# A change to a kernel

A Trainium2 kernel in raw Bass. Each change is traced through the code before it is run; then its result is given, and at the end why.

## The inputs

From the reference program:

~~~python
kernel_name = 'mk_gnn_resnorm_d1_gnn_r8_07de26'
~~~

The reference program's inputs, by name, type and shape:

~~~text
x: float32 [12500, 64]
src: int32 [400000]
dst: int32 [400000]
L0_gnn_w_lin: float32 [64, 64]
L0_gnn_b_lin: float32 [64]
L0_gnn_enc_in_w: float32 [64, 192]
L0_gnn_enc_in_b: float32 [192]
L0_gnn_enc_out_w: float32 [64, 64]
L0_gnn_enc_out_b: float32 [64]
L0_gnn_enc_ff_w: float32 [64, 64]
L0_gnn_enc_ff_b: float32 [64]
L0_gnn_pma_lin_w: float32 [64, 64]
L0_gnn_pma_lin_b: float32 [64]
L0_gnn_pma_seed: float32 [1, 64]
L0_gnn_pma_in_w: float32 [64, 192]
L0_gnn_pma_in_b: float32 [192]
L0_gnn_pma_out_w: float32 [64, 64]
L0_gnn_pma_out_b: float32 [64]
L0_gnn_pma_ff_w: float32 [64, 64]
L0_gnn_pma_ff_b: float32 [64]
L0_gnn_dec_in_w: float32 [64, 192]
L0_gnn_dec_in_b: float32 [192]
L0_gnn_dec_out_w: float32 [64, 64]
L0_gnn_dec_out_b: float32 [64]
L0_gnn_dec_ff_w: float32 [64, 64]
L0_gnn_dec_ff_b: float32 [64]
~~~

## The kernel

This version passes the check below. Parts that the changes do not touch are left out, as marked.

~~~python
from contextlib import ExitStack
import concourse.bass as bass
from concourse import mybir
ALU = mybir.AluOpType
ACT = mybir.ActivationFunctionType
F32 = mybir.dt.float32
I32 = mybir.dt.int32
BF16 = mybir.dt.bfloat16
AX_X = mybir.AxisListType.X
P = 128
D = 64
DEG = 32
QUADS = P // DEG
OCT = 8
PAIRS = OCT // 2
OCTS_PER_IT = P // (QUADS * OCT)
RING = 8
MASKED = -3.0e38
FLT_MAX = 3.4028234663852886e38
EPS = 1e-5
SAMPLES = 1250
SAMPLE_TILES = 10
ROW = 3 * D
CHUNK = 4
STAGED = 16
DIRECT = 4
DIRECT_BUFFER = (0, 1, 0, 2)
PERIOD = 16
L_SCORES = 1
L_SOFTMAX = 2
L_NORM = 3
L_ATTEND = 4
L_H2 = 4
L_FF = 4
L_PMA = 4
L_BACK = 5
L_MASK2 = 8
L_SEED = 8
L_SEED_T = 9
L_WEIGHTS = 10
L_POOL = 11
L_DEC1 = 12
L_DEC2 = 13
L_OUT = 14
L_Y = 15
AT_SEARCH = -6
AT_STRETCH = -8
AT_ROWS = -16
class Step:
    def __init__(self, group, at, octets):
        self.group, self.at, self.looped, self.octets = group, at, not isinstance(group, int), octets
    def octet(self, lag):
        n = self.group * PERIOD + (self.at - lag)
        return n if self.looped else min(n, self.octets)
    def batch(self, lag):
        return self.group * (PERIOD // 2) + (self.at - lag) // 2
    def iteration(self, lag):
        return self.group * (PERIOD // 4) + (self.at - lag) // 4
    def round(self, lag):
        return self.group * (PERIOD // RING) + (self.at - lag) // RING
    def slot(self, lag, n):
        return (self.at - lag) % n
    def has(self, lag):
        return self.looped or 0 <= self.at - lag < self.octets
    def has_batch(self, lag):
        return (self.at - lag) % 2 == 0 and (self.looped or 0 <= self.at - lag < self.octets)
    def has_even(self, lag):
        return self.has_iteration(lag) and (self.at - lag) // 4 % 2 == 0
    def has_odd(self, lag):
        return self.has_iteration(lag) and (self.at - lag) // 4 % 2 == 1
    def has_iteration(self, lag):
        return (self.at - lag) % 4 == 0 and (self.looped or 0 <= self.at - lag < self.octets)
def wait(eng, sem, count):
    if isinstance(count, int) and count <= 0:
        return
    eng.wait_ge(sem, count)
def wait_apart(eng, sem, count, passed):
    if isinstance(count, int) and count <= 0:
        return
    eng.wait_ge(sem, count)
    if not isinstance(count, int):
        eng.sem_inc(passed, 1)
def gnn_kernel(nc, a, out):
    x, src, dst = a["x"], a["src"], a["dst"]
    w = {k[len("L0_gnn_"):]: v for k, v in a.items() if k.startswith("L0_gnn_")}
    N, E = x.shape[0], src.shape[0]
    ITS = -(-N // P)
    NPAD = ITS * P
    LAST = N - (ITS - 1) * P
    FULL = ITS - 1
    CHUNKS = -(-ITS // CHUNK)
    OCTETS = -(-N // (QUADS * OCT))
    STRIDE = E // SAMPLES
    WIN = STRIDE + DEG
    assert x.shape[1] == D and SAMPLES * STRIDE == E and STRIDE % DEG == 0 and WIN < 512 and ITS % 2 == 0
    SAMPLE_ROWS = SAMPLES // SAMPLE_TILES
    assert (SAMPLES - 1) // 16 * 16 == SAMPLES - 2 and ITS - (CHUNKS - 1) * CHUNK == 2 and CHUNKS > STAGED
    assert STAGED * CHUNK * ROW == RING * OCT * ROW
    BITS = 9
    def tiles_of(octet):
        if not isinstance(octet, int):
            return OCT
        return min(max(-(-N // QUADS) - octet * OCT, 0), OCT)
    LOOP_FROM = L_Y + 1
    GROUPS = (OCTETS - LOOP_FROM) // PERIOD - 1
    LOOP_TO = LOOP_FROM + PERIOD * GROUPS
    END = OCTETS + L_Y
    EARLY = (LOOP_TO - 1 - L_Y) // OCTS_PER_IT + 1
    NORM_PARTS = 7
    PARTS = [(EARLY * i // NORM_PARTS, EARLY * (i + 1) // NORM_PARTS) for i in range(NORM_PARTS)] + [(EARLY, ITS)]
    assert LOOP_TO + 1 + 2 * NORM_PARTS < END
    with ExitStack() as ctx:
        def sb(name, shape, dt=F32):
            return ctx.enter_context(nc.sbuf_tensor(name, shape, dt))
        def sem(name):
            return ctx.enter_context(nc.semaphore(name))
        win_table = nc.dram_tensor("win_table", (SAMPLES, 2 * WIN), I32).ap()
        table = nc.dram_tensor("node_table", (N, ROW), F32).ap()
# ... lines 119 to 122 left out
        h2 = sb("h2", [P, 2, 512])
        xb = sb("xb", [P, 2, 512])
# ... lines 125 to 129 left out
        top = sb("top", [P, 16])
# ... lines 131 to 133 left out
        count_turned = sb("count_turned", [P, DEG])
# ... lines 135 to 157 left out
        quad_of = sb("quad_of", [P, QUADS])
# ... lines 159 to 178 left out
        COLS = ["b_lin", "ff_b", "pma_b", "seed", "bq2", "bk2", "bv2", "bo2", "bff2", "bv3", "bo3", "bff3",
                "qs", "b1", "b3", "c2", "bv1", "bo1", "bq1", "q_b"]
        col = {n: i for i, n in enumerate(COLS)}
        def c_(n, rows_=D):
            return cols[0:rows_, col[n]:col[n] + 1]
# ... lines 184 to 191 left out
        win_idx = sb("win_idx", [P, 2], I32)
        win_first = sb("win_first", [P, DIRECT])
        win_elem = sb("win_elem", [P, DIRECT], I32)
        windows = sb("windows", [P, 3, 2 * WIN + DEG], I32)
        odd_row = sb("odd_row", [P, 1])
        odd_idx = sb("odd_idx", [P, 1], I32)
        odd_turned = sb("odd_turned", [P, 2, DEG], I32)
        below = sb("below", [P, 1])
        below_i = sb("below_i", [P, 1], I32)
        upto = sb("upto", [P, 1])
        below_bits = sb("below_bits", [P, BITS], I32)
        bit_of = sb("bit_of", [P, BITS], I32)
        count = sb("count", [P, 2, 1])
        count_quad = sb("count_quad", [P, 2, QUADS])
        staged = gathered[:, :, :].rearrange("p s n -> p (s n)").rearrange("p (c n) -> p c n", c=STAGED)
        turned = qT[:, 0:2, 0:2 * P]
        ps = ctx.enter_context(nc.psum_tensor("ps", [P, 8, 512], F32))
        B_Q, B_HX, B_S, B_AV, B_FF, B_POOL, B_SEED = 0, 1, 2, 4, 5, 6, 7
        ps_scores = ps[:, B_S:B_S + 2, :].rearrange("p h n -> p (h n)").rearrange("p (h n) -> p h n", h=2)[:, :, 0:256]
        ps_slots = ps_scores.rearrange("p h (t j) -> p h t j", j=DEG)
        ps_iota = ps[:, B_S, 256:256 + DEG]
        ps_seed = ps[:, B_SEED, 0:P]
        ps_seedT = ps[:, B_POOL, P:2 * P]
        ps_fin = ps[:, B_POOL, 2 * P:3 * P]
        psf = ps[:, :, :].rearrange("p b n -> p (b n)")
        ps_samples = psf[:, 5 * 512:5 * 512 + SAMPLES]
# ... lines 218 to 252 left out
        bits_ok = sem("bits_ok")
        shifted = sem("shifted")
        count_ok = sem("count_ok")
# ... lines 256 to 265 left out
        ff_ps = sem("ff_ps")
        xb_sb = sem("xb_sb")
        pma_ps = sem("pma_ps")
# ... lines 269 to 273 left out
        s_sb = sem("s_sb")
        s_top = sem("s_top")
        s_diff = sem("s_diff")
# ... lines 277 to 312 left out
        def steps(eng, body):
            for t in range(LOOP_FROM):
                body(Step(0, t, OCTETS))
            with eng.Fori(0, GROUPS) as group:
                for k in range(PERIOD):
                    body(Step(group, LOOP_FROM + k, OCTETS))
            for t in range(LOOP_TO, END + 1):
                body(Step(0, t, OCTETS))
        WEIGHT_LOADS = []
        def vec(name, lo=0, hi=D):
            return w[name][lo:hi].rearrange("(n o) -> n o", o=1)
        def load(dst_ap, src_ap):
            WEIGHT_LOADS.append((dst_ap, src_ap))
        FIRST_LOADS = [(wlin[0:D, :], w["w_lin"]), (wraw, w["enc_in_w"]), (mats["enc_out"][:, :], w["enc_out_w"]),
# ... lines 327 to 352 left out
        DIAG_LOADS = [(ff_diag[0:D, 0:D], w["enc_ff_w"]), (ff_diag[D:P, D:P], w["enc_ff_w"]),
                      (pma_diag[0:D, 0:D], w["pma_lin_w"]), (pma_diag[D:P, D:P], w["pma_lin_w"])]
        ALL_WEIGHTS = 16 * (len(WEIGHT_LOADS) + len(DIAG_LOADS))
        POOL_CONSTS = 4
        X_PARTS = [(0, 12), (12, 32), (32, 52), (52, 76), (76, FULL)]
        def part_of(m):
            return sum(1 for lo, _ in X_PARTS if lo <= m) - 1 if m < FULL else len(X_PARTS)
        def by_partition(t):
            return t[0:FULL * P].rearrange("(p m) d -> p m d", m=FULL)
        @block.sync
        def _(sp):
# ... lines 364 to 386 left out
            for c, edges in enumerate((dst, src)):
# ... lines 388 to 390 left out
                sp.dma_start(win_table[whole:SAMPLES, c * WIN:(c + 1) * WIN],
                             bass.AP(tensor=edges.tensor, offset=whole * STRIDE, ap=[[E - WIN - whole * STRIDE, 2], [1, WIN]])
                             ).then_inc(table_in, 16)
            def odd_rows(b, count):
                wait_apart(sp, odd_turned_ready, count, sp_passed)
                for q in range(QUADS):
                    _, at = nc.values_load_multi_w_load_instructions(
                        odd_turned[DEG * q:DEG * q + 1, b, :], engines=(mybir.EngineType.SP,), min_val=0,
                        max_val=SAMPLES - 1, skip_runtime_bounds_check_because="a count of the samples, less one")
                    for j in range(DEG):
                        sp.dma_start(windows[DEG * q + j:DEG * q + j + 1, 1 + b, 0:2 * WIN],
                                     win_table[bass.ds(at[j], 1), :]).then_inc(odd_in[b][q], 16)
            sp.wait_ge(table_in, 64)
            with sp.Fori(0, (ITS - 6) // 4) as pair:
# ... lines 405 to 408 left out
            for part, (lo, end) in enumerate(PARTS):
                sp.wait_ge(normed, part + 1)
                hi = min(end, ITS - 1)
                sp.dma_start(by_partition(out)[:, lo:hi, :], rows[:, lo:hi, :]).then_inc(out_done, 16)
# ... lines 413 to 418 left out
        def _(pool):
# ... lines 420 to 423 left out
            pool.wait_ge(pool_zero, 1)
            def one_where_zero(view, pattern, base, mult=1):
                nc.gpsimd.affine_select(out=view, in_=view, compare_op=ALU.not_equal, fill=1.0, base=base,
                                        pattern=pattern, channel_multiplier=mult).then_inc(pool_cst, 1)
            one_where_zero(ident[:, :], [[-1, P]], 0)
            def gather_windows(even, at):
                wait_apart(pool, win_idx_ready, even - 1, pool_passed)
                pool.indirect_dma_start(
                    out=windows[:, 0, 0:2 * WIN], out_offset=None, in_=win_table,
                    in_offset=bass.IndirectOffsetOnAxis(ap=win_idx[:, at:at + 1], axis=0)).then_inc(win_in[0], 16)
            def gather_direct(u):
                pool.wait_ge(win_elem_ready, u + 1)
                for c, edges in enumerate((dst, src)):
                    pool.indirect_dma_start(
                        out=windows[:, DIRECT_BUFFER[u], c * WIN:(c + 1) * WIN], out_offset=None,
                        in_=edges.rearrange("(n o) -> n o", o=1),
                        in_offset=bass.IndirectOffsetOnAxis(ap=win_elem[:, u:u + 1], axis=0)).then_inc(win_in[DIRECT_BUFFER[u]], 16)
            for u in range(2):
                gather_direct(u)
            for i in range(len(tab_out)):
                stored = 2 if i == len(tab_out) - 1 else 8
                pool.wait_ge(tab_out[i], 16 * stored)
            def step(s):
                if not s.has(0):
                    return
                if not s.looped and s.at in (0, 4):
                    u = 2 + s.at // 4
                    pool.wait_ge(idx_ready, u - 1)
                    gather_direct(u)
                if s.has_even(AT_STRETCH) and (s.looped or s.at >= 8):
                    wait_apart(pool, idx_ready, s.iteration(AT_STRETCH) - 1, pool_passed)
                    if not s.looped and s.at == 8:
                        pool.wait_ge(table_in, 64)
                    gather_windows(s.round(AT_STRETCH), s.slot(AT_STRETCH, PERIOD) // RING)
                wait_apart(pool, av_ps, s.octet(RING - 1), pool_passed)
                if s.has_iteration(0):
                    wait_apart(pool, idx_ready, s.iteration(0) + 1, pool_passed)
                first = s.slot(0, PERIOD) * OCT
                for t in range(tiles_of(s.octet(0))):
                    pool.indirect_dma_start(
                        out=gathered[:, s.slot(0, RING), t * ROW:(t + 1) * ROW], out_offset=None, in_=table,
                        in_offset=bass.IndirectOffsetOnAxis(
                            ap=idx[:, first // DEG, first % DEG + t:first % DEG + t + 1], axis=0),
                    ).then_inc(g_in[s.slot(0, RING)], 16)
            steps(pool, step)
        @block.tensor
        def _(pe):
# ... lines 471 to 478 left out
            def both(t):
                return t.rearrange("p a b -> p (a b)")
# ... lines 481 to 489 left out
            def turn_x(c):
                last = min((c + 1) * CHUNK, ITS)
                for i in sorted({part_of(m) for m in range(c * CHUNK, last)}):
                    pe.wait_ge(x_in[i], 16)
                wait(pe, x_copied, c - 1)
                for k in range((last - c * CHUNK) // 2):
                    m = c * CHUNK + 2 * k
                    mm = pe.transpose(ps[:, c % 2, k * P:(k + 1) * P],
                                      rows[:, m:m + 2, :].rearrange("p m d -> p (m d)"), ident[:, :])
                mm.then_inc(x_turned, 1)
# ... lines 500 to 538 left out
            def turn(s, c, bank):
                for p in range(PAIRS):
                    lo = 2 * p * ROW + c
                    mm = pe.transpose(ps[:, bank, p * P:(p + 1) * P],
                                      gathered[:, s.slot(0, RING), lo:lo + 2 * ROW - 2:3], ident[:, :])
                return mm
            def step(s):
# ... lines 546 to 564 left out
                if s.has_iteration(L_WEIGHTS):
                    wait(pe, p2_norm, s.iteration(L_WEIGHTS) + 1)
                    pe.transpose(ps_seedT, scores2[:, :], ident[:, :]).then_inc(seedT_ps, 1)
                if s.has(L_BACK):
                    if s.has(1):
                        wait(pe, h_sb, s.octet(0))
                    else:
                        wait(pe, back_sb, s.octet(L_BACK))
                    wait(pe, xp_sb, s.octet(L_BACK - 1))
                    for p in range(PAIRS):
                        mm = pe.transpose(ps[:, B_HX, p * P:(p + 1) * P],
# ... lines 576 to 578 left out
                    if c == 0:
                        wait(pe, s2_sb, s.iteration(L_BACK))
                    for p in range(PAIRS):
                        mm = pe.matmul(ps_seed[DEG * c:DEG * c + DEG, :], seed_u[:, 6 - 2 * p:38 - 2 * p],
# ... lines 583 to 585 left out
                if s.has(L_FF):
                    wait(pe, xp_sb, s.octet(L_FF))
                    wait(pe, h2_sb, s.octet(L_FF - 1))
                    pe.matmul(ps[:, B_FF, :], ff_diag[:, :], h2[:, s.slot(L_FF, 2), :], start=True, stop=True
                              ).then_inc(ff_ps, 1)
                if s.has_iteration(L_POOL):
                    wait(pe, weights2_ok, s.iteration(L_POOL) + 1)
                    wait(pe, y_ok, s.iteration(L_POOL))
                    wait(pe, back_sb, s.octet(L_POOL - OCTS_PER_IT))
                    for c in range(OCTS_PER_IT):
                        mm = pe.matmul(ps[DEG * c:DEG * c + DEG, B_POOL, :],
# ... lines 597 to 603 left out
                if s.has_iteration(L_OUT):
                    if s.has_iteration(L_WEIGHTS):
                        wait(pe, weights2_ok, s.iteration(L_WEIGHTS) + 1)
                    fin_op(s, L_OUT, decr_ok, ps_fin[:, 0:D], decr, ident)
                if s.has(0):
                    wait(pe, q_sb, s.octet(0))
                    landed = tiles_of(s.octet(0))
                    if landed:
                        pe.wait_ge(g_in[s.slot(0, RING)], s.round(0) * (16 * OCT) + 16 * landed)
                    turn(s, 0, B_Q).then_inc(q_ps, 1)
                    if s.has(L_BACK):
                        wait(pe, back_sb, s.octet(L_BACK - 1))
                    else:
                        wait(pe, h_sb, s.octet(0))
                    turn(s, 1, B_HX).then_inc(h_ps, 1)
                if s.has(L_PMA):
                    wait(pe, xb_sb, s.octet(L_PMA - 1))
                    pe.matmul(ps[:, B_FF, :], pma_diag[:, :], xb[:, s.slot(L_PMA, 2), :], start=True, stop=True
                              ).then_inc(pma_ps, 1)
                if s.has_batch(L_SCORES):
                    wait(pe, p_norm, s.batch(L_SCORES))
                    wait(pe, q_sb, s.octet(L_SCORES - 2))
                    wait_apart(pe, h_sb, s.octet(L_SCORES - 2), pe_passed)
                    if s.has_iteration(L_SCORES):
                        m = s.iteration(L_SCORES)
                        wait_apart(pe, count_ok, m + 1, pe_passed)
                        par = s.slot(L_SCORES, RING) // OCTS_PER_IT
                        pe.matmul(ps_counts[:, 0:QUADS], fold, count_quad[:, par, :], start=True, stop=True)
                        pe.matmul(ps_counts[:, QUADS:QUADS + 1], pool_perm, count[:, par, :], start=True, stop=True)
                    for par in range(2):
                        for p in range(PAIRS):
                            for q in range(QUADS):
                                for h in range(2):
                                    lo = p * P + DEG * q
                                    hi = D * h
                                    mm = pe.matmul(
                                        ps[DEG * q:DEG * q + DEG, B_S + h,
                                           (PAIRS * par + p) * DEG:(PAIRS * par + p + 1) * DEG],
                                        qT[hi:hi + D, s.slot(L_SCORES - par, 4), lo:lo + DEG],
# ... lines 643 to 645 left out
            def fin_op(s, lag, ready, out_, lhs, rhs):
                wait_apart(pe, ready, s.iteration(lag) + 1, pe_passed)
                if rhs is ident:
                    mm = pe.transpose(out_, lhs[:, :], rhs[0:lhs.shape[0], 0:lhs.shape[0]])
                else:
                    mm = pe.matmul(out_, lhs[:, :], rhs[:, :], start=True, stop=True)
                mm.then_inc(fin_ps, 1)
            steps(pe, step)
        @block.scalar
        def _(act):
            def copy(o, i):
                return nc.scalar.activation(o, i, ACT.Copy)
            for d_, s_ in FIRST_LOADS:
                act.dma_start(d_, s_).then_inc(w_first, 16)
            def turned_x(c):
                width = P * (min((c + 1) * CHUNK, ITS) - c * CHUNK) // 2
                act.wait_ge(x_turned, c + 1)
                wait(act, tab_ps, c - 1)
                copy(turned[:, c % 2, 0:width], ps[:, c % 2, 0:width]).then_inc(x_copied, 1)
# ... lines 665 to 674 left out
            def step(s):
                if s.has_iteration(L_DEC2):
                    wait(act, fin_ps, s.iteration(L_DEC2) * 6 + 2)
                    nc.scalar.activation(hid1[:, :], ps_fin[0:D, :], ACT.Identity, bias=c_("b1")).then_inc(hid1_ok, 1)
                if s.has_iteration(L_OUT):
                    wait(act, fin_ps, s.iteration(L_OUT) * 6 + 4)
                    nc.scalar.activation(hid2[:, :], ps_fin[0:D, :], ACT.Identity, bias=c_("b3")).then_inc(hid2_ok, 1)
                if s.has_iteration(L_SEED_T):
                    wait(act, s2_diff, s.iteration(L_SEED_T) + 1)
                    nc.scalar.activation(scores2[:, :], scores2[:, :], ACT.Exp).then_inc(p2_exp, 1)
                if s.has_iteration(L_DEC1):
                    wait(act, fin_ps, s.iteration(L_DEC1) * 6 + 1)
                    copy(pooledT[:, :], ps_fin[0:D, :]).then_inc(pooledT_ok, 1)
                if s.has(L_BACK):
                    act.wait_ge(back_ps, s.octet(L_BACK - 1))
                    wait(act, pool_ps, s.iteration(L_BACK) - 1)
                    copy(xp_rows[:, s.slot(L_BACK, RING), :], ps[:, B_HX, :]).then_inc(back_sb, 1)
                if s.has_batch(L_SOFTMAX):
                    wait(act, s_diff, s.batch(L_SOFTMAX) + 1)
                    nc.scalar.activation(ps_scores, ps_scores, ACT.Exp).then_inc(p_exp, 1)
                if s.has(0):
                    act.wait_ge(q_ps, s.octet(-1))
                    wait(act, s_ps, s.batch(4) + 1)
                    nc.scalar.activation(qT[:, s.slot(0, 4), :], ps[:, B_Q, :], ACT.Identity, bias=c_("q_b", P)
                                         ).then_inc(q_sb, 1)
                    act.wait_ge(h_ps, s.octet(-1))
                    wait(act, h2_sb, s.octet(RING - 1))
                    copy(hT[:, s.slot(0, RING), :], ps[:, B_HX, :]).then_inc(h_sb, 1)
                if s.has(L_PMA):
                    act.wait_ge(pma_ps, s.octet(L_PMA - 1))
                    wait(act, seed_ps, s.octet(L_PMA + 1))
                    nc.scalar.activation(xp[:, s.slot(L_PMA, 2), :], ps[:, B_FF, :], ACT.Relu,
                                         bias=c_("pma_b", P)).then_inc(xp_sb, 1)
                if not s.looped and s.at == LOOP_TO + 2:
                    deviation(0, EARLY, 1)
            def deviation(lo, hi, n):
                act.wait_ge(ln_ok, 5 * n)
                nc.scalar.activation(lnv[:, 3, lo:hi], lnv[:, 2, lo:hi], ACT.Sqrt, bias=eps[:, 0:1], scale=1.0
                                     ).then_inc(ln_std, 1)
# ... lines 714 to 716 left out
        def _(dve):
            V = nc.vector
            chained = [0]
            def link(ins):
                chained[0] += 1
                ins.then_inc(dve_chain, 1)
                dve.wait_ge(dve_chain, chained[0])
# ... lines 724 to 750 left out
            def weights_done(ins, n):
                ins.then_inc(w_tab, 1)
                dve.wait_ge(w_tab, n)
# ... lines 754 to 769 left out
            V.tensor_tensor(sample_diag[:, :, :],
                            ident[0:SAMPLE_ROWS, 0:SAMPLE_ROWS].unsqueeze(1).broadcast_to(
                                (SAMPLE_ROWS, SAMPLE_TILES, SAMPLE_ROWS)),
                            sample_f[:, :].unsqueeze(2).broadcast_to((SAMPLE_ROWS, SAMPLE_TILES, SAMPLE_ROWS)),
                            ALU.mult).then_inc(samples_sb, 1)
            dve.wait_ge(samples_ps, 3)
            last = V.tensor_copy(samples[:, :], ps_samples)
            last.then_inc(samples_read, 1)
            dve.wait_ge(samples_read, 1)
            link(V.memset(samples[:, 0:1], -1.0))
            def count_rows(u, h, count):
                V.tensor_scalar(flags[0][:, :], samples[:, :], node_f[:, bass.ds(u, 1)], None, ALU.is_lt, ALU.add,
                                accum_out=win_row[:, h:h + 1]).then_inc(sampled, 1)
                dve.wait_ge(sampled, count)
            def even_rows_of(u, half, at):
                count_rows(u, at, half + 3)
                V.tensor_scalar(win_idx[:, at:at + 1], win_row[:, at:at + 1], -1.0, None, ALU.add).then_inc(win_idx_ready, 1)
            def odd_rows_of(u, b, count):
                V.tensor_scalar(flags[0][:, :], samples[:, :], node_f[:, bass.ds(u, 1)], None, ALU.is_lt, ALU.add,
                                accum_out=odd_row[:, :]).then_inc(odd_row_ok, 1)
                dve.wait_ge(odd_row_ok, count)
                V.tensor_scalar(odd_idx[:, :], odd_row[:, :], -1.0, None, ALU.add).then_inc(odd_idx_ok, 1)
                wait_apart(dve, odd_idx_ok, count, dve_passed)
                V.transpose(odd_turned[:, b, :], odd_idx[:, :].broadcast_to((P, DEG))).then_inc(odd_turned_ready, 1)
            def elements_of(u):
                count_rows(u, u % 2, u + 1)
                V.tensor_scalar(win_first[:, u:u + 1], win_row[:, u % 2:u % 2 + 1], -1.0, float(STRIDE), ALU.add, ALU.mult
                                ).then_inc(win_first_ok, 1)
                dve.wait_ge(win_first_ok, u + 1)
                V.tensor_scalar(win_elem[:, u:u + 1], win_first[:, u:u + 1], float(E - WIN), None, ALU.min
                                ).then_inc(win_elem_ready, 1)
            def even_landed(half):
                direct = 2 if not isinstance(half, int) else min(half + 1, 2)
                dve.wait_ge(win_in[0], half * 16 + (16 + 16 * direct))
            def odd_landed(b, times):
                for q in range(QUADS):
                    dve.wait_ge(odd_in[b][q], times * (16 * DEG))
            def search(u, h, buffer, at):
                dst_win = windows[:, buffer, 0:WIN]
                src_win = windows[:, buffer, WIN:2 * WIN + DEG]
                node = node_f[:, bass.ds(u, 1)]
                V.tensor_scalar(flags[1][:, :], dst_win, node, None, ALU.is_lt, ALU.add, accum_out=below[:, :]
                                ).then_inc(found, 1)
                V.tensor_scalar(flags[2][:, :], dst_win, node, None, ALU.is_le, ALU.add, accum_out=upto[:, :]
                                ).then_inc(found, 1)
                dve.wait_ge(found, u * 2 + 2)
                V.tensor_copy(below_i[:, :], below[:, :]).then_inc(found_int, 1)
                V.tensor_scalar(count[:, h, :], upto[:, :], below[:, :], float(DEG), ALU.subtract, ALU.min
                                ).then_inc(found_int, 1)
                dve.wait_ge(found_int, u * 2 + 2)
                V.tensor_tensor(below_bits[:, :], below_i[:, :].broadcast_to((P, BITS)), bit_of[:, :], ALU.bitwise_and
                                ).then_inc(bits_ok, 1)
                V.tensor_scalar(count_quad[:, h, :], quad_of[:, :], count[:, h, :], None, ALU.mult).then_inc(count_ok, 1)
                V.transpose(count_turned[:, :], count[:, h, :].broadcast_to((P, DEG))).then_inc(bits_ok, 1)
                wait_apart(dve, bits_ok, u * 2 + 2, dve_passed)
                V.tensor_copy(count_slot[:, bass.ds(u * DEG, DEG)], count_turned[:, :])
                for b in reversed(range(BITS)):
                    far = min((1 << b) - 1, WIN - (1 << b)) + DEG
                    V.copy_predicated(src_win[:, 0:far], below_bits[:, b:b + 1].broadcast_to((P, far)),
                                      src_win[:, 1 << b:(1 << b) + far]).then_inc(shifted, 1)
                    wait_apart(dve, shifted, u * BITS + (BITS - b), dve_passed)
                V.transpose(idx[:, at, :], src_win[:, 0:DEG]).then_inc(idx_ready, 1)
            elements_of(0)
            def table_odd(c):
                pairs = (min((c + 1) * CHUNK, ITS) - c * CHUNK) // 2
                dve.wait_ge(tab_ps, c + 1)
                if c >= STAGED:
                    dve.wait_ge(tab_out[(c - STAGED) // 8], 16 * 8)
                V.tensor_copy(staged[:, c % STAGED, :].rearrange("p (k h n) -> p k h n", k=2, h=2)[:, 0:pairs, 1, :],
                              ps[:, 2 + c % 2, 0:pairs * ROW].rearrange("p (k n) -> p k n", k=pairs)
                              ).then_inc(tab_odd, 1)
# ... lines 841 to 853 left out
            def mark(ins):
                marked[0] += 1
                ins.then_inc(prep, 1)
                dve.wait_ge(prep, marked[0])
# ... lines 858 to 884 left out
            def by_slot(ap):
                return ap.rearrange("p (t j) -> p t j", j=DEG)
            iota_slots = iota_j[:, :].unsqueeze(1).broadcast_to((P, 2, DEG))
            def step(s):
                if s.has(L_H2):
                    wait(dve, av_ps, s.octet(L_H2 - 1))
                    wait(dve, ff_ps, s.octet(L_H2 + 1))
                    V.scalar_tensor_tensor(h2[:, s.slot(L_H2, 2), :], ps[:, B_AV, :], c_("bo1", P),
                                           hT[:, s.slot(L_H2, RING), :], ALU.add, ALU.add).then_inc(h2_sb, 1)
                if s.has_iteration(L_WEIGHTS):
                    wait(dve, seedT_ps, s.iteration(L_WEIGHTS) + 1)
                    wait(dve, pool_ps, s.iteration(L_WEIGHTS))
                    V.tensor_tensor(
                        weights2[:, :, :, :],
                        ps_seedT.rearrange("p (c t) -> p c t", c=OCTS_PER_IT)[:, :, 0:OCT].unsqueeze(3).broadcast_to(
                            (P, OCTS_PER_IT, OCT, QUADS)),
                        quad_of[:, :].unsqueeze(1).unsqueeze(1).broadcast_to((P, OCTS_PER_IT, OCT, QUADS)),
                        ALU.mult).then_inc(weights2_ok, 1)
                if s.has_iteration(L_DEC2):
                    m = s.iteration(L_DEC2)
# ... lines 905 to 909 left out
                if s.has_batch(L_SOFTMAX):
                    n = s.batch(L_SOFTMAX)
                    dve.wait_ge(s_ps, n + 1)
                    V.tensor_tensor(
                        empty[:, :].rearrange("p (h t j) -> p h t j", h=2, j=DEG),
                        ps_iota.unsqueeze(1).unsqueeze(1).broadcast_to((P, 2, OCT, DEG)),
                        count_slot[:, bass.ds(n * 16, 16)].rearrange("p (t h) -> p h t", h=2).unsqueeze(3).broadcast_to(
                            (P, 2, OCT, DEG)), ALU.is_ge).then_inc(mask_ok, 1)
                    if s.has_iteration(L_SOFTMAX):
                        m = s.iteration(L_SOFTMAX)
                        V.tensor_copy(count_seed[:, bass.ds(m, 1), :].rearrange("p m a -> p (m a)"), ps_counts[:, 0:QUADS])
                        V.tensor_scalar(nonempty[:, bass.ds(m, 1)], ps_counts[:, QUADS:QUADS + 1], 0.0, None, ALU.is_gt
                                        ).then_inc(counts_read, 1)
                    dve.wait_ge(mask_ok, n + 1)
                    V.scalar_tensor_tensor(ps_scores, empty[:, :].rearrange("p (h n) -> p h n", h=2), MASKED, ps_scores,
                                           ALU.mult, ALU.add).then_inc(s_sb, 1)
                if s.has_batch(L_NORM):
                    pr = probs[:, s.slot(L_NORM, 4) // 2, :]
                    n = s.batch(L_NORM)
                    dve.wait_ge(p_exp, n + 1)
                    V.tensor_reduce(total[:, :].rearrange("p (h t) -> p h t", h=2), ps_slots, AX_X, ALU.add
                                    ).then_inc(p_sum, 1)
                if s.has_batch(L_NORM):
                    dve.wait_ge(p_sum, n + 1)
                    V.reciprocal(share[:, :], total[:, :]).then_inc(p_share, 1)
                if s.has_batch(L_NORM):
                    dve.wait_ge(p_share, n + 1)
                    V.tensor_tensor(pr.rearrange("p (h t j) -> p h t j", h=2, j=DEG), ps_slots,
                                    share[:, :].rearrange("p (h t) -> p h t", h=2).unsqueeze(3).broadcast_to(
                                        (P, 2, OCT, DEG)), ALU.mult).then_inc(p_norm, 1)
                part = -1 if s.looped else s.at - (LOOP_TO + 1)
                if part == 0:
                    moments(0, EARLY, 0)
                part = part // 2 - 1 if part % 2 == 0 and part // 2 <= NORM_PARTS else -1
                if part >= 0:
                    norm_shift(part)
                if s.has(L_FF):
                    wait(dve, ff_ps, s.octet(L_FF - 1))
                    wait(dve, pma_ps, s.octet(L_FF + 1))
                    V.scalar_tensor_tensor(xb[:, s.slot(L_FF, 2), :], ps[:, B_FF, :], c_("ff_b", P),
                                           h2[:, s.slot(L_FF, 2), :], ALU.add, ALU.max).then_inc(xb_sb, 1)
                if part >= 0:
                    norm_scale(part)
                if s.has_batch(L_SOFTMAX):
                    n = s.batch(L_SOFTMAX)
                    dve.wait_ge(s_sb, n + 1)
                    V.tensor_reduce(top[:, :].rearrange("p (h t) -> p h t", h=2), ps_slots, AX_X, ALU.max
                                    ).then_inc(s_top, 1)
                if s.has_batch(L_SOFTMAX):
                    dve.wait_ge(s_top, n + 1)
                    V.tensor_tensor(ps_slots, ps_slots,
                                    top[:, :].rearrange("p (h t) -> p h t", h=2).unsqueeze(3).broadcast_to(
                                        (P, 2, OCT, DEG)), ALU.subtract).then_inc(s_diff, 1)
                if s.has_batch(L_NORM):
                    dve.wait_ge(p_norm, n + 1)
                    wait(dve, av_ps, s.octet(L_NORM + 2))
                    to_diagonal(s, pr, 0, QUADS)
                if s.has_iteration(L_Y):
                    y_rows(s)
                if s.has_iteration(L_MASK2):
                    m = s.iteration(L_MASK2)
                    wait(dve, s2_sb, m)
                    dve.wait_ge(counts_read, m + 1)
                    V.tensor_tensor(empty2[:, :].rearrange("p (a j) -> p a j", j=DEG),
                                    iota_j[:, :].unsqueeze(1).broadcast_to((P, QUADS, DEG)),
                                    count_seed[:, bass.ds(m, 1), :].rearrange("p m a -> p (m a)").unsqueeze(2)
                                    .broadcast_to((P, QUADS, DEG)), ALU.is_ge).then_inc(m2_cmp, 1)
                    dve.wait_ge(m2_cmp, m + 1)
                    V.tensor_scalar(empty2[:, :], empty2[:, :], MASKED, None, ALU.mult).then_inc(m2_ok, 1)
                if s.has_iteration(L_SEED):
                    m = s.iteration(L_SEED)
                    dve.wait_ge(m2_ok, m + 1)
                    dve.wait_ge(seed_ps, s.octet(L_SEED - 4))
                    wait(dve, seedT_ps, m)
                    V.scalar_tensor_tensor(scores2[:, :], ps_seed, c_("c2", P), empty2[:, :], ALU.add, ALU.add
                                           ).then_inc(s2_sb, 1)
                if s.has_iteration(L_SEED):
                    m = s.iteration(L_SEED)
                    dve.wait_ge(s2_sb, m + 1)
                    V.tensor_reduce(top2[:, :], by_slot(scores2[:, :]), AX_X, ALU.max).then_inc(s2_top, 1)
                    dve.wait_ge(s2_top, m + 1)
                    V.tensor_tensor(by_slot(scores2[:, :]), by_slot(scores2[:, :]),
                                    top2[:, :].unsqueeze(2).broadcast_to((P, QUADS, DEG)), ALU.subtract
                                    ).then_inc(s2_diff, 1)
                if s.has_iteration(L_SEED_T):
                    m = s.iteration(L_SEED_T)
                    dve.wait_ge(p2_exp, m + 1)
                    V.tensor_reduce(total2[:, :], by_slot(scores2[:, :]), AX_X, ALU.add).then_inc(p2_sum, 1)
                    dve.wait_ge(p2_sum, m + 1)
                    V.reciprocal(share2[:, :], total2[:, :]).then_inc(p2_share, 1)
# ... lines 1000 to 1002 left out
                                    ).then_inc(p2_norm, 1)
                if s.has_iteration(L_POOL):
                    m = s.iteration(L_POOL)
                    dve.wait_ge(pool_ps, m + 1)
                    V.tensor_tensor(pool_part[:, :].rearrange("p (t d) -> p t d", d=D),
                                    ps[:, B_POOL, :].rearrange("p (t d) -> p t d", d=D),
                                    tile_of[:, :].unsqueeze(2).broadcast_to((P, OCT, D)), ALU.mult
                                    ).then_inc(pool_own, 1)
                    dve.wait_ge(pool_own, m + 1)
                    wait(dve, fin_ps, m * 6 - 5 if s.looped or m > 0 else 0)
                    V.tensor_reduce(pooled[:, :], pool_part[:, :].rearrange("p (t d) -> p d t", d=D), AX_X, ALU.add
                                    ).then_inc(pooled_ok, 1)
                if s.has_iteration(AT_SEARCH) and (s.looped or s.at >= 2):
                    u = s.iteration(AT_SEARCH)
                    for lag in (10, 9, 8, 7):
                        if s.has(lag):
                            dve.wait_ge(g_in[s.slot(lag, RING)], s.round(lag) * (16 * OCT) + 16 * OCT)
                    if s.has_even(AT_SEARCH):
                        even_landed(s.round(AT_SEARCH))
                        search(u, 0, 0, s.slot(AT_SEARCH, PERIOD) // OCTS_PER_IT)
                    elif not s.looped and u < DIRECT:
                        dve.wait_ge(win_in[2], 32)
                        search(u, 1, 2, u)
                    else:
                        b = s.slot(AT_SEARCH, PERIOD) // RING
                        odd_landed(b, s.group + (s.at - AT_SEARCH) // PERIOD)
                        search(u, 1, 1 + b, s.slot(AT_SEARCH, PERIOD) // OCTS_PER_IT)
                if s.has_even(AT_ROWS):
                    even_rows_of(s.iteration(AT_ROWS), s.round(AT_ROWS), s.slot(AT_ROWS, PERIOD) // RING)
                if s.has_odd(AT_ROWS):
                    odd_rows_of(s.iteration(AT_ROWS), s.slot(AT_ROWS, PERIOD) // RING, s.round(AT_ROWS) - 1)
            def to_diagonal(s, pr, first, last):
                for q in range(first, last):
                    lo = DEG * q
                    V.transpose(probs_diag[lo:lo + DEG, s.slot(L_NORM, 4) // 2, :, lo:lo + DEG],
                                pr[lo:lo + DEG, :].rearrange("p (t j) -> p t j", j=DEG)).then_inc(p_diag, 1)
            def out_rows(s):
                m = s.iteration(L_OUT)
                if s.has_iteration(L_WEIGHTS):
                    dve.wait_ge(seedT_ps, s.iteration(L_WEIGHTS) + 1)
                dve.wait_ge(fin_ps, m * 6 + 5)
                V.scalar_tensor_tensor(dec[:, :], ps_fin[0:D, :], c_("bff3"), hid2[:, :], ALU.add, ALU.max
                                       ).then_inc(dec_ok, 1)
                dve.wait_ge(dec_ok, m + 1)
                V.tensor_scalar(decr[:, :], dec[:, :], 0.0, FLT_MAX, ALU.max, ALU.min).then_inc(decr_ok, 1)
            def y_rows(s):
                if s.at == L_Y:
                    for i in range(len(x_in)):
                        dve.wait_ge(x_in[i], 16)
                m = s.iteration(L_Y)
                dve.wait_ge(fin_ps, m * 6 + 6)
                row = rows[:, bass.ds(m, 1), :].rearrange("p m d -> p (m d)")
                V.scalar_tensor_tensor(row, ps_fin[:, 0:D], nonempty[:, bass.ds(m, 1)], row, ALU.mult, ALU.add
                                       ).then_inc(y_ok, 1)
                dve.wait_ge(y_ok, m + 1)
                V.bn_stats(stats[:, bass.ds(m, 1), :].rearrange("p m n -> p (m n)"), row).then_inc(stats_ok, 1)
            def moments(lo, hi, before):
                dve.wait_ge(stats_ok, hi)
                mean, half, var = (lnv[:, i, lo:hi] for i in range(3))
                done = 5 * before
                V.tensor_tensor(mean, stats[:, lo:hi, 1], stats[:, lo:hi, 4], ALU.add).then_inc(ln_ok, 1)
                V.tensor_tensor(half, stats[:, lo:hi, 1], stats[:, lo:hi, 4], ALU.subtract).then_inc(ln_ok, 1)
                V.tensor_tensor(var, stats[:, lo:hi, 2], stats[:, lo:hi, 5], ALU.add).then_inc(ln_ok, 1)
                dve.wait_ge(ln_ok, done + 3)
                V.scalar_tensor_tensor(half, half, D / 4.0, half, ALU.mult, ALU.mult).then_inc(ln_ok, 1)
                V.tensor_scalar(mean, mean, 0.5, None, ALU.mult)
                dve.wait_ge(ln_ok, done + 4)
                link(V.tensor_tensor(var, var, half, ALU.add))
                V.tensor_scalar(var, var, 1.0 / D, None, ALU.mult).then_inc(ln_ok, 1)
            def by_row(part, i):
                lo, hi = PARTS[part]
                return lnv[:, i, lo:hi].unsqueeze(2).broadcast_to((P, hi - lo, D))
            def norm_shift(part):
                lo, hi = PARTS[part]
                if lo in (0, EARLY):
                    first, last = (0, EARLY) if lo == 0 else (EARLY, ITS)
                    dve.wait_ge(ln_std, 1 if lo == 0 else 2)
                    V.reciprocal(lnv[:, 4, first:last], lnv[:, 3, first:last]).then_inc(ln_inv, 1)
                V.tensor_tensor(rows[:, lo:hi, :], rows[:, lo:hi, :], by_row(part, 0), ALU.subtract
                                ).then_inc(ln_shifted, 1)
            def norm_scale(part):
                lo, hi = PARTS[part]
                dve.wait_ge(ln_inv, 1 if lo < EARLY else 2)
                dve.wait_ge(ln_shifted, part + 1)
                V.tensor_tensor(rows[:, lo:hi, :], rows[:, lo:hi, :], by_row(part, 4), ALU.mult).then_inc(normed, 1)
            steps(dve, step)
            moments(EARLY, ITS, 1)
            norm_shift(NORM_PARTS)
            norm_scale(NORM_PARTS)
_OUT = (12500, 64)
def kernel(**inputs):
# ... lines 1094 to 1098 left out
    for name, value in inputs.items():
        arr = np.ascontiguousarray(value)
        arrays[f"in_{name}"] = arr
        args[name] = nc.dram_tensor(f"in_{name}", arr.shape, mybir.dt.from_np(arr.dtype), kind="ExternalInput").ap()
    out = nc.dram_tensor("out_rows", _OUT, F32, kind="ExternalOutput").ap()
# ... lines 1104 to 1107 left out
~~~

## The check

Each version is built for the chip and then run in the instruction-level simulator with its race detector on. The run must end, and the outputs must be finite and agree with the reference within bounds. A version can fail by a data race, a semaphore race, a deadlock, NaN or inf, wrong values, a read of memory that it has not written, or a refusal by the build. The simulator fills memory that was never written with NaN and refuses most reads of bytes that still belong to an earlier tile.

## Change 1, to the kernel above

~~~diff
--- before.py
+++ after.py
@@ -28,24 +28,25 @@
 PERIOD = 16
 L_SCORES = 1
 L_SOFTMAX = 2
-L_NORM = 3
-L_ATTEND = 4
-L_H2 = 4
-L_FF = 4
-L_PMA = 4
-L_BACK = 5
-L_MASK2 = 8
-L_SEED = 8
-L_SEED_T = 9
-L_WEIGHTS = 10
-L_POOL = 11
-L_DEC1 = 12
-L_DEC2 = 13
-L_OUT = 14
-L_Y = 15
-AT_SEARCH = -6
-AT_STRETCH = -8
-AT_ROWS = -16
+L_NORM = 2
+L_ATTEND = 3
+L_H2 = 3
+L_FF = 3
+L_PMA = 3
+L_BACK = 4
+L_MASK2 = 7
+L_SEED = 7
+L_SEED_T = 8
+L_WEIGHTS = 9
+L_POOL = 10
+L_DEC1 = 11
+L_DEC2 = 12
+L_OUT = 13
+L_Y = 14
+AT_SEARCH = -7
+AT_STRETCH = -9
+AT_EVEN_ROWS = -13
+AT_ODD_ROWS = -17
 class Step:
     def __init__(self, group, at, octets):
         self.group, self.at, self.looped, self.octets = group, at, not isinstance(group, int), octets
@@ -446,13 +447,13 @@
             def step(s):
                 if not s.has(0):
                     return
-                if not s.looped and s.at in (0, 4):
-                    u = 2 + s.at // 4
+                if not s.looped and s.at in (0, 12 + AT_STRETCH):
+                    u = 2 + (s.at > 0)
                     pool.wait_ge(idx_ready, u - 1)
                     gather_direct(u)
-                if s.has_even(AT_STRETCH) and (s.looped or s.at >= 8):
+                if s.has_even(AT_STRETCH) and (s.looped or s.at >= 16 + AT_STRETCH):
                     wait_apart(pool, idx_ready, s.iteration(AT_STRETCH) - 1, pool_passed)
-                    if not s.looped and s.at == 8:
+                    if not s.looped and s.at == 16 + AT_STRETCH:
                         pool.wait_ge(table_in, 64)
                     gather_windows(s.round(AT_STRETCH), s.slot(AT_STRETCH, PERIOD) // RING)
                 wait_apart(pool, av_ps, s.octet(RING - 1), pool_passed)
@@ -923,6 +924,29 @@
                     dve.wait_ge(mask_ok, n + 1)
                     V.scalar_tensor_tensor(ps_scores, empty[:, :].rearrange("p (h n) -> p h n", h=2), MASKED, ps_scores,
                                            ALU.mult, ALU.add).then_inc(s_sb, 1)
+                if s.has_batch(L_SOFTMAX):
+                    n = s.batch(L_SOFTMAX)
+                    dve.wait_ge(s_sb, n + 1)
+                    V.tensor_reduce(top[:, :].rearrange("p (h t) -> p h t", h=2), ps_slots, AX_X, ALU.max
+                                    ).then_inc(s_top, 1)
+                if s.has_batch(L_SOFTMAX):
+                    dve.wait_ge(s_top, n + 1)
+                    V.tensor_tensor(ps_slots, ps_slots,
+                                    top[:, :].rearrange("p (h t) -> p h t", h=2).unsqueeze(3).broadcast_to(
+                                        (P, 2, OCT, DEG)), ALU.subtract).then_inc(s_diff, 1)
+                part = -1 if s.looped else s.at - (LOOP_TO + 1)
+                if part == 0:
+                    moments(0, EARLY, 0)
+                part = part // 2 - 1 if part % 2 == 0 and part // 2 <= NORM_PARTS else -1
+                if part >= 0:
+                    norm_shift(part)
+                if s.has(L_FF):
+                    wait(dve, ff_ps, s.octet(L_FF - 1))
+                    wait(dve, pma_ps, s.octet(L_FF + 1))
+                    V.scalar_tensor_tensor(xb[:, s.slot(L_FF, 2), :], ps[:, B_FF, :], c_("ff_b", P),
+                                           h2[:, s.slot(L_FF, 2), :], ALU.add, ALU.max).then_inc(xb_sb, 1)
+                if part >= 0:
+                    norm_scale(part)
                 if s.has_batch(L_NORM):
                     pr = probs[:, s.slot(L_NORM, 4) // 2, :]
                     n = s.batch(L_NORM)
@@ -937,29 +961,6 @@
                     V.tensor_tensor(pr.rearrange("p (h t j) -> p h t j", h=2, j=DEG), ps_slots,
                                     share[:, :].rearrange("p (h t) -> p h t", h=2).unsqueeze(3).broadcast_to(
                                         (P, 2, OCT, DEG)), ALU.mult).then_inc(p_norm, 1)
-                part = -1 if s.looped else s.at - (LOOP_TO + 1)
-                if part == 0:
-                    moments(0, EARLY, 0)
-                part = part // 2 - 1 if part % 2 == 0 and part // 2 <= NORM_PARTS else -1
-                if part >= 0:
-                    norm_shift(part)
-                if s.has(L_FF):
-                    wait(dve, ff_ps, s.octet(L_FF - 1))
-                    wait(dve, pma_ps, s.octet(L_FF + 1))
-                    V.scalar_tensor_tensor(xb[:, s.slot(L_FF, 2), :], ps[:, B_FF, :], c_("ff_b", P),
-                                           h2[:, s.slot(L_FF, 2), :], ALU.add, ALU.max).then_inc(xb_sb, 1)
-                if part >= 0:
-                    norm_scale(part)
-                if s.has_batch(L_SOFTMAX):
-                    n = s.batch(L_SOFTMAX)
-                    dve.wait_ge(s_sb, n + 1)
-                    V.tensor_reduce(top[:, :].rearrange("p (h t) -> p h t", h=2), ps_slots, AX_X, ALU.max
-                                    ).then_inc(s_top, 1)
-                if s.has_batch(L_SOFTMAX):
-                    dve.wait_ge(s_top, n + 1)
-                    V.tensor_tensor(ps_slots, ps_slots,
-                                    top[:, :].rearrange("p (h t) -> p h t", h=2).unsqueeze(3).broadcast_to(
-                                        (P, 2, OCT, DEG)), ALU.subtract).then_inc(s_diff, 1)
                 if s.has_batch(L_NORM):
                     dve.wait_ge(p_norm, n + 1)
                     wait(dve, av_ps, s.octet(L_NORM + 2))
@@ -1012,7 +1013,7 @@
                     wait(dve, fin_ps, m * 6 - 5 if s.looped or m > 0 else 0)
                     V.tensor_reduce(pooled[:, :], pool_part[:, :].rearrange("p (t d) -> p d t", d=D), AX_X, ALU.add
                                     ).then_inc(pooled_ok, 1)
-                if s.has_iteration(AT_SEARCH) and (s.looped or s.at >= 2):
+                if s.has_iteration(AT_SEARCH) and (s.looped or s.at >= 8 + AT_SEARCH):
                     u = s.iteration(AT_SEARCH)
                     for lag in (10, 9, 8, 7):
                         if s.has(lag):
@@ -1027,10 +1028,10 @@
                         b = s.slot(AT_SEARCH, PERIOD) // RING
                         odd_landed(b, s.group + (s.at - AT_SEARCH) // PERIOD)
                         search(u, 1, 1 + b, s.slot(AT_SEARCH, PERIOD) // OCTS_PER_IT)
-                if s.has_even(AT_ROWS):
-                    even_rows_of(s.iteration(AT_ROWS), s.round(AT_ROWS), s.slot(AT_ROWS, PERIOD) // RING)
-                if s.has_odd(AT_ROWS):
-                    odd_rows_of(s.iteration(AT_ROWS), s.slot(AT_ROWS, PERIOD) // RING, s.round(AT_ROWS) - 1)
+                if s.has_even(AT_EVEN_ROWS) and (s.looped or s.at >= 16 + AT_EVEN_ROWS):
+                    even_rows_of(s.iteration(AT_EVEN_ROWS), s.round(AT_EVEN_ROWS), s.slot(AT_EVEN_ROWS, PERIOD) // RING)
+                if s.has_odd(AT_ODD_ROWS) and (s.looped or s.at >= 20 + AT_ODD_ROWS):
+                    odd_rows_of(s.iteration(AT_ODD_ROWS), s.slot(AT_ODD_ROWS, PERIOD) // RING, s.round(AT_ODD_ROWS) - 1)
             def to_diagonal(s, pr, first, last):
                 for q in range(first, last):
                     lo = DEG * q
~~~

### Trace

1. The hunks in order.
   - Constants: L_NORM 3→2, and every later lag down by one (L_ATTEND, L_H2, L_FF, L_PMA 3; L_BACK 4; L_Y 14). AT_SEARCH −6→−7, AT_STRETCH −8→−9. AT_ROWS −16 splits into −13 (even) and −17 (odd).
   - Pool step: guards for direct gathers and stretches; touches `windows`, `win_in`, `idx_ready`, `win_idx_ready`.
   - DVE step: `top`/subtract (`s_top`, `s_diff`) and the FF block (`xb`, bank 5) move above the norm block; `ps_scores` (banks 2, 3).
   - Search guard: `idx`, `count`, `count_quad`, `count_slot`, `windows`.
   - Row guards: `win_idx`, `odd_turned`.

2. Loop bounds. N=12500 gives OCTETS=391, ITS=98. LOOP_FROM=15, GROUPS=(391−15)//16−1=22, LOOP_TO=367, END=405. EARLY=(367−1−14)//4+1=89. `LOOP_TO + 1 + 2 * NORM_PARTS` = 382 < 405 holds. `moments(0, EARLY, 0)` at 368 needs 89 `stats_ok`; iteration 88's `y_rows` runs at 88·4+14=366. `if s.at == L_Y` meets 14, inside the first unrolled stretch. Bounds hold.

3. Does norm in the same step as softmax deadlock? DVE at even t issues mask, max and subtract (`s_diff`), then FF, then `dve.wait_ge(p_exp, n + 1)`. ACT's exp waits `s_diff` n+1, already issued. Among ACT's earlier ops in the step, the back copy waits `back_ps` t−3; PE's transpose for it waits `h_sb` t and `xp_sb` t−3, both from ACT step t−1. DVE's FF wait needs PE's FF matmul, which needs `h2_sb` t−2, issued at the top of the same DVE step. No cycle in the printed lines; the PE attend lines are left out.

4. Diagonal reuse. Batch n at step 2n+2 writes `probs_diag` half n%2, last read for octets 2n−4 and 2n−3. `wait(dve, av_ps, s.octet(L_NORM + 2))` asks for t−4=2n−2 octets attended, which covers both. Scores for batch n+1 at PE step 2n+3 wait `p_norm` n+1, now issued at step 2n+2. Closed.

5. Pool gathers. u=2 goes at step 0 after `idx_ready` 1 (buffer 0 free of u=0). u=3 goes at step 12−9=3 into buffer 2. The first stretch is at step 7: iteration 4, waits `idx_ready`≥3, so search 2 has left buffer 0; `win_idx_ready`≥1 comes from DVE step 3 ((3+13)/4=4). Search 4 at step 9 waits `win_in[0]` ≥ 2·16+48=80=32+32+16. The counts agree.

6. Odd rows. Step 3 gives u=5, b=0, count 1; step 11 gives u=7, b=1, count 2. Search 5 is at step 13, `times`=20//16=1. Buffer 2 is read by search 3 at step 5, before u=7's rows at step 11. `odd_turned[:, 0]` is rewritten for u=9 at step 19, after search 5 waited all four `odd_in[0]`. SP's loop body is left out.

7. The `idx` slot reuse. Search u at step t=4u−7 rewrites the slot of u−4, used by octets 4u−16..4u−13 = t−9..t−6. The loop still reads `for lag in (10, 9, 8, 7)`, so octet t−6 is not waited on directly. Is its gather still reading `idx`? DVE's h2 in the same step waits `av_ps` t−2; PE attends octets only after turning them behind `pe.wait_ge(g_in[...])`. Octet t−6 has therefore landed, through PE. The missing lag is covered.

8. The two halves of `count` and `count_quad`. Search u writes half h = u%2: `V.tensor_scalar(count[:, h, :], ...)` and `V.tensor_scalar(count_quad[:, h, :], ...).then_inc(count_ok, 1)`. PE reads half m%2 at step 4m+1: `pe.matmul(ps_counts[:, 0:QUADS], fold, count_quad[:, par, :], ...)` and then `count[:, par, :]`. The next writer of that half is search m+2.
   - Before: search m+2 ran at DVE step 4(m+2)−6=4m+2. That step is a softmax step, and `dve.wait_ge(s_ps, n + 1)` with n=2m stood ahead of the search. The batch whose `s_ps` it needs is issued by PE behind the count matmuls, and the Trainium skill's tensor-engine page says matmuls complete in program order. So the read was over.
   - After: search m+2 runs at DVE step 4m+1, the very step in which PE reads. Softmax needs an even step, so its `s_ps` wait is not there.

9. Does any other DVE wait at step 4m+1 cover the read? First trip, t=1: `s.has(L_H2)` and `s.has(L_FF)` are false at lag 3, and no batch, weights, seed, pool or output lag is live. Apart from DVE's own semaphores, the search (u=2, h=0) waits only `win_in[0]`≥64, which comes from Pool's direct gathers of u=0 and u=2. None of these depends on PE's count matmul for m=0. PE meanwhile sits at step 1 behind `q_sb`, `h_sb` and `g_in` for octets 0 and 1, gathers that Pool issues after u=2's windows. `count_ok`≥1 orders only the producer ahead of the reader, not the reader ahead of the next writer.

10. Middle trip, t=17 (m=4, u=6, half 0). DVE waits `av_ps` 15, `ff_ps` 15, `pma_ps` 13, and `seedT_ps` for the weights. In PE's step the FF and weights instructions precede `turn` and the score block, so those waits do not reach the count matmuls of step 17. The printed `fin_ps` waits for the output chain ask for op 5 of 6, while PE issues its L_OUT op before scores too. `g_in` of octets 7..10 and the `win_in` wait concern DMA. Nothing closes it in the loop either.

11. The last writer, u=97 at step 381, meets PE's read for m=95 at step 381: the same pairing. Where `ps_counts` lies is left out; its reader at step 4m+2 keeps the `s_ps` wait, so nothing is claimed there.

12. Weighing: the moved softmax, the stretch and the row schedules hold in the printed lines. The search moved into the PE step that still reads its target half, and a wait that protected this (`s_ps` at the following even step) now comes after the write. It is unordered from step 1 on, on every schedule. Wrong counts could follow, but a detector meets the unordered write to `count`/`count_quad` first. The forecast is a data race between DVE's search and PE's count matmuls in SBUF.

Verdict before the run: it fails with a data race (chance of passing: 5 in 100).

### Result

The version failed with a data race.

~~~text
RaceCondition: Single-core race (core 0)
READ(count_quad) without proper synchronization with prior op WRITE(count_quad) which is DVE instruction #149, but this READ is only synchronized with DVE instructions through #143.
Prior Instruction I-10408 : DVE TensorScalarPtr out=[dt.float32@count_quad_set:[[8, 128], [1, 4]]] in=[dt.float32@quad_of_set:[[4, 128], [1, 4]], dt.float32@count_set:[[2, 128], [1, 1]]] op0=AluOpType.mult reverse0=False op1=AluOpType.bypass reverse1=False apply_transpose=False is_tensor_scalar_addr=False is_scalar_tensor_tensor=False is_tensor_tensor_scan=False negate_second_output=False  update:S[count_ok]++1
Current Instruction I-4757 :  PE Matmult wait:S[count_ok]>=1 out=[dt.float32@ps_set+1792:[[4096, 128], [1, 4]]] in=[dt.float32@count_quad_set:[[8, 128], [1, 4]], dt.float32@consts_set:[[512, 128], [1, 128]]] start_tensor_calc=True stop_tensor_calc=True tile_size=(128, 128) tile_position=(0, 0) 
~~~

## Trying a fix

Steps 8 and 9 found it: the search for u=m+2 writes the half that PE's count matmuls read in step 4m+1. The message's WRITE(`count_quad`), DVE #149, is that search's multiply; PE's READ through I-4757 is synchronized only through #143. `count` shares the slip.

~~~diff
--- before.py
+++ after.py
@@ -203,6 +203,6 @@
         below_bits = sb("below_bits", [P, BITS], I32)
         bit_of = sb("bit_of", [P, BITS], I32)
-        count = sb("count", [P, 2, 1])
-        count_quad = sb("count_quad", [P, 2, QUADS])
+        count = sb("count", [P, PERIOD // OCTS_PER_IT, 1])
+        count_quad = sb("count_quad", [P, PERIOD // OCTS_PER_IT, QUADS])
         staged = gathered[:, :, :].rearrange("p s n -> p (s n)").rearrange("p (c n) -> p c n", c=STAGED)
         turned = qT[:, 0:2, 0:2 * P]
@@ -629,5 +629,5 @@
                         m = s.iteration(L_SCORES)
                         wait_apart(pe, count_ok, m + 1, pe_passed)
-                        par = s.slot(L_SCORES, RING) // OCTS_PER_IT
+                        par = s.slot(L_SCORES, PERIOD) // OCTS_PER_IT
                         pe.matmul(ps_counts[:, 0:QUADS], fold, count_quad[:, par, :], start=True, stop=True)
                         pe.matmul(ps_counts[:, QUADS:QUADS + 1], pool_perm, count[:, par, :], start=True, stop=True)
@@ -816,11 +816,11 @@
                 dve.wait_ge(found, u * 2 + 2)
                 V.tensor_copy(below_i[:, :], below[:, :]).then_inc(found_int, 1)
-                V.tensor_scalar(count[:, h, :], upto[:, :], below[:, :], float(DEG), ALU.subtract, ALU.min
+                V.tensor_scalar(count[:, at, :], upto[:, :], below[:, :], float(DEG), ALU.subtract, ALU.min
                                 ).then_inc(found_int, 1)
                 dve.wait_ge(found_int, u * 2 + 2)
                 V.tensor_tensor(below_bits[:, :], below_i[:, :].broadcast_to((P, BITS)), bit_of[:, :], ALU.bitwise_and
                                 ).then_inc(bits_ok, 1)
-                V.tensor_scalar(count_quad[:, h, :], quad_of[:, :], count[:, h, :], None, ALU.mult).then_inc(count_ok, 1)
-                V.transpose(count_turned[:, :], count[:, h, :].broadcast_to((P, DEG))).then_inc(bits_ok, 1)
+                V.tensor_scalar(count_quad[:, at, :], quad_of[:, :], count[:, at, :], None, ALU.mult).then_inc(count_ok, 1)
+                V.transpose(count_turned[:, :], count[:, at, :].broadcast_to((P, DEG))).then_inc(bits_ok, 1)
                 wait_apart(dve, bits_ok, u * 2 + 2, dve_passed)
                 V.tensor_copy(count_slot[:, bass.ds(u * DEG, DEG)], count_turned[:, :])
~~~

With four slots, the next writer of PE's slot m%4 is search m+4 at DVE step 4m+9. The softmax of step 4m+2 has by then waited `s_ps` behind the count matmuls. `at` already equals u%4 for `idx`. No wait is added, so no cycle arises. The cost is 40 bytes per partition; the remaining risk is a left-out use of the two tensors or a fault hidden behind this one. Chance of passing: 83 in 100.

The patched version passed the check.

The run confirms that the race is gone and that no other fault in this check stood behind it; the patched version was not run on a chip. The patch cures the fault and adds no wait. It keeps every line of the change and gives up 40 bytes per partition. That `at` equals u%4 is printed for the searches in `step`; for the earliest searches, whose calls are left out, the try took it as given.

## Why change 1 failed

A buffer half may be rewritten only once its old reader is known to be finished. Before the change, search m+2 ran at step 4m+2 behind `dve.wait_ge(s_ps, n + 1)` with n=2m. PE issues that batch's scores behind the count matmuls, and the Trainium skill's tensor-engine page says that matmuls complete in order. By the code a chip can also give PE the counts of the wrong nodes; not run.

The trace in hindsight. Steps 8 and 9 decided it, and they hold: the write came ahead of the `s_ps` wait, from the first trip on.

Steps 3 and 7 rested partly on the left-out attend lines, step 6 on SP's left-out loop body, and step 10 on left-out calls of the output chain. The patched version keeps the reordered norm, the stretches and the rows, so its run settles the doubts of steps 3, 6 and 7 for the check only. The message shows the first trip alone, so step 10 remains a reading of the code.

To carry over. When a producer is moved earlier, recheck every buffer it overwrites: find the wait that showed the old reader was finished, and see whether it, or another wait that shows the same, still comes before the write. If none does, and no drain or barrier orders the two either, a wait ahead of the write or more slots for the buffer can cure it.
